# A change to a kernel

A Trainium2 kernel in raw Bass for eight cores. Each change is traced through the code before it is run; then its result is given, and at the end why.

## The kernel

This version passes the check below. Parts that the changes do not touch are left out, as marked.

~~~python
from contextlib import ExitStack
import numpy as np
import concourse.mybir as mybir
F32 = mybir.dt.float32
F32R = mybir.dt.float32r
ACT = mybir.ActivationFunctionType
ALU = mybir.AluOpType
AX_X = mybir.AxisListType.X
P = 128
NCORES = 8
BATCH, TOK, D = 4, 256, 128
SHARES = NCORES // BATCH
QT = TOK // P
KEYS, CTX = 64, 96
H = 16
HD0, HD1 = 8, 64
HP = H // 2
NT0 = H // 4
FF = 512
FK = FF // P
EPS = 1e-5
SCALE0, SCALE1 = HD0 ** -0.5, HD1 ** -0.5
BANK = 512
RING = 7
ACT_ROWS = (0,)
WARM = 9
R = 32
V0C, V1C = HD0 + 1, HD1 + 1
PHASES = ["sa0", "ca0", "ff0", "sa1", "ca1", "ff1"]
def offsets(cols):
    out, at = {}, 0
    for name, n in cols.items():
        out[name] = at
        at += n
    return out, at
VEC_COLS = {"ident": P, **{f"g{n}": 1 for n in range(6)}, **{f"b{n}": 1 for n in range(6)},
            "bq": 1, "bk": 1, "bk_part": NT0, "part": NT0, "cbq": 1, "cbk": 1, "b1m": FK, "bp": 2 * FK,
            "mask": H, "bv": 1, "cbv": 1, "one_hot": NT0}
VEC_AT, VEC_N = offsets(VEC_COLS)
ROWS = ["bo0", "cbo0", "b2m", "bo1", "bo2", "bf"]
WA_AT, WA_N = offsets({"wq0": P, "wk0": P, "wv0": P})
WB_AT, WB_N = offsets({"wo0": P, "cwq0": P, "cwo0": P, "w1": FF, "w2": FF})
WC_AT, WC_N = offsets({"wq1": H * HD1, "wk1": H * HD1, "wv1": H * HD1})
WD_AT, WD_N = offsets({"wo1": H * HD1, "wo2": H * HD1, "wp": 2 * FF, "wf": FF})
ORDER = """
sa0: ln ln nm nm T pre: hot sa0: T pre: hot hot sa0: q0 k0 v0 v0 b0 b0 c0 b0 e0 b0 pv0 c0 b0 e0 b0 pv0 o0 c0 b0 pre: ck0 sa0: e0 b0 pv0 o0 c0 e0 pv0 o0 pre: cv1 sa0: o0 oT ca0: ln ln sa0: oT wo0 ca0: nm sa0: wo0 pre: ck1 ca0: up nm T pre: hot ca0: T up q0c q0c n0 n0 pre: qk ca0: x0 s0 a0 x0 pre: hot hot hot ca0: a0 pvc0 pre: hot ca0: pvc0 o0 o0 ff0: ln ca0: oT oT ff0: ln nm ca0: wo0 wo0 pre: g1 ff0: nm up T T w1 up w1 sa1: ln ff0: w1 sa1: ln nm nm ff0: w1 w2 pre: qk hot sa1: T T split split t1 t1 up v1 v1 b1 b1 t1 v1 t1 b1 mc v1 b1 c1 c1 c1 up c1 pv1 mc pv1 c1 c1 c1 c1 pv1 o1 pv1 o1 o1 wo1 ca1: ln sa1: o1 ca1: nm up sa1: wo1 wo1 wo1 pre: vw ca1: T s1 s1 pre: hot ca1: s1 nr nr s1 pT pre: hot hot ca1: pT nr pre: hot ca1: pvc1 nr pT pT ff1: ln ca1: pvc1 pvc1 pvc1 pre: hot hot ff1: nm up pre: hot hot hot ff1: T wp wp wp wp w2
"""
def schedule():
    out, counts, phase = [], {}, None
    for token in ORDER.split():
        if token.endswith(":"):
            phase = token[:-1]
            continue
        i = counts.get((token, phase), 0)
        counts[token, phase] = i + 1
        out.append((token, phase, i))
    return out
SCHEDULE = schedule()
NE = 9
EXPS = [(s, k) for s in SCHEDULE if s[0] in ("e0", "c1", "pT", "s0") for k in range({"e0": 4, "s0": 4}.get(s[0], 1))]
def reader(step):
    kind, ph, i = step
    return {"e0": ("pv0", ph, i), "c1": ("pv1", ph, i // 2), "pT": ("pvc1", ph, i), "s0": ("pvc0", ph, 1)}[kind]
assert all(SCHEDULE.index(("nm", ph, i)) < SCHEDULE.index((kind, ph, i)) for kind, ph, i in SCHEDULE if kind == "up")
assert all(SCHEDULE.index(reader(old[0])) < SCHEDULE.index(new[0]) for old, new in zip(EXPS, EXPS[NE:]))
assert SCHEDULE.index(("s0", "ca0", 0)) < SCHEDULE.index(("a0", "ca0", 0)) < SCHEDULE.index(("x0", "ca0", 1))
class Tally:
    def __init__(self, **incs):
        self.start, self.incs, n = {}, incs, 0
        for s in SCHEDULE:
            self.start[s] = n
            n += incs.get(s[0], 0)
    def at(self, step, k=None):
        return self.start[step] + (self.incs[step[0]] if k is None else k)
class Ring:
    def __init__(self, size, **uses):
        self.use, per_bank, n = {}, [0] * size, 0
        for s in SCHEDULE:
            for k in range(uses.get(s[0], 0)):
                per_bank[n % size] += 1
                self.use[s, k] = (n % size, per_bank[n % size])
                n += 1
            if s[0] == "hot":
                self.use[s, 0] = (n % size, per_bank[n % size] + 1)
def build(nc, x_in, ctx_in, wa_in, wb_in, wc_in, wd_in, kv0_in, kv1_in, vec_in, rows_in, out):
    ln_n = Tally(ln=3)
    rstd_n = Tally(ln=1)
    z_n = Tally(nm=1)
    hi_n = Tally(q0=1, k0=1, q0c=1, t1=1, wp=1)
    banks = Ring(RING, T=1, v0=1, q0=1, k0=1, b0=2, c0=4, pv0=1, o0=1, oT=1, wo0=1, ck0=1, ck1=1, cv1=1, g1=2, vw=2, q0c=1, mc=1,
                 pvc0=1, n0=2, x0=1, s0=4, w1=1, qk=2, t1=1, v1=1, b1=2, c1=1, pv1=1, o1=1, s1=1, pT=1, wp=1)
    s1_nth = {step: n for n, step in enumerate(s for s in SCHEDULE if s[0] == "s1")}
    slot_of = {(*s, k): n % NE for n, (s, k) in enumerate(EXPS)}
    ctx = ExitStack()
    with ctx:
        def sb(name, shape, dt=F32):
            return ctx.enter_context(nc.sbuf_tensor(name, shape, dt))
        def sem(name):
            return ctx.enter_context(nc.semaphore(name))
        wa, wb, wc, wd = sb("wa", [P, WA_N]), sb("wb", [P, WB_N]), sb("wc", [P, WC_N]), sb("wd", [P, WD_N])
        kv0, kv1 = sb("kv0", [CTX, 2 * D]), sb("kv1", [P, 3, H * HD1])
        vec, rows = sb("vec", [P, VEC_N]), sb("rows", [P, len(ROWS), D])
        ct = sb("ct", [CTX, 2, KEYS])
        identr = sb("identr", [P, P], F32R)
        select_row = sb("select_row", [P, NT0, P], F32R)
        x, xb, z = sb("x", [P, QT, D]), sb("xb", [P, QT, D]), sb("z", [P, QT, D])
        stats, mv, ve, rstd = sb("stats", [P, QT, 6]), sb("mv", [P, QT, 2]), sb("ve", [P, QT]), sb("rstd", [P, QT])
        minus_half = sb("minus_half", [P, 1])
        h = sb("h", [P, TOK])
        qf, qh, kf = sb("qf", [P, TOK]), sb("qh", [P, TOK], F32R), sb("kf", [P, TOK])
        kp, kph = sb("kp", [P, NT0, TOK]), sb("kph", [P, NT0, TOK], F32R)
        mx0 = sb("mx0", [P, QT, NT0, 4], F32R)
        v32 = sb("v32", [P, QT, H, R])
        sums0 = sb("sums0", [P, NT0, TOK])
        rden0 = sb("rden0", [P, 2, H])
        on0, onT0 = sb("on0", [P, QT, H, HD0]), sb("onT0", [P, TOK])
        kc, kx, kxh = sb("kc", [P, KEYS]), sb("kx", [P, H, KEYS]), sb("kxh", [P, H, KEYS], F32R)
        maskx = sb("maskx", [P, H, KEYS], F32R)
        mxc, augc = sb("mxc", [P, QT, H, HD0], F32R), sb("augc", [P, TOK], F32R)
        vb0 = sb("vb0", [P, HP, R])
        qc, qch = sb("qc", [P, TOK]), sb("qch", [P, TOK], F32R)
        kb1 = sb("kb1", [P, HP, P])
        g1 = sb("g1", [P, H * KEYS])
        vb1, vw = sb("vb1", [P, HP, P]), sb("vw", [P, HP, P])
        rsum, rrow = sb("rsum", [P, 4, 4]), sb("rrow", [P, 4, 4])
        mxq = sb("mxq", [P, 4, 4])
        less = kp
        pq = v32[:].rearrange("p t h r -> p (t h r)").rearrange("p (n c) -> p n c", n=NT0)
        wvh, wvl = sb("wvh", [P, H * HD1], F32R), sb("wvl", [P, H * HD1], F32R)
        hh, hl = sb("hh", [P, TOK], F32R), sb("hl", [P, TOK], F32R)
# ... lines 131 to 136 left out
        gT = sb("gT", [P, FK, TOK])
        onT1 = gT[:].rearrange("p k t -> p (k t)").rearrange("p (w q) -> p w q", w=HP)
        ge = sb("ge", [P, FK, P])
        blank = sb("blank", [P, BANK], F32R)
        unused = sb("unused", [P, 5])
        probs = sb("probs", [P, NE, BANK])
        bank = [ctx.enter_context(nc.psum_tensor(f"bank{i}", [P, BANK], F32)) for i in range(RING + 1)]
        sums = bank[RING]
        x_loaded, vec_loaded, rows_loaded = sem("x_loaded"), sem("vec_loaded"), sem("rows_loaded")
        wa_loaded = sem("wa_loaded")
        wb_loaded, wc_loaded, wd_loaded = sem("wb_loaded"), sem("wc_loaded"), sem("wd_loaded")
        ctx_loaded, kv1_loaded = sem("ctx_loaded"), sem("kv1_loaded")
        stored = sem("stored")
        bank_full = [sem(f"bank_full{i}") for i in range(RING)]
        bank_taken = [sem(f"bank_taken{i}") for i in range(RING)]
        sums_full = sem("sums_full")
        half_set, blank_zeroed = sem("half_set"), sem("blank_zeroed")
        ident_set = sem("ident_set")
        mx1_zeroed, kb1_zeroed = sem("mx1_zeroed"), sem("kb1_zeroed")
        v32_made, v65_made = sem("v32_made"), sem("v65_made")
        vb0_made, vb1_zeroed, select_row_set, kx_set = sem("vb0_made"), sem("vb1_zeroed"), sem("select_row_set"), sem("kx_set")
        kp_set, kph_set = sem("kp_set"), sem("kph_set")
        kc_set, mxc_zeroed, first_scores = sem("kc_set"), sem("mxc_zeroed"), sem("first_scores")
        ln_step, rstd_set, z_set = sem("ln_step"), sem("rstd_set"), sem("z_set")
        xb_set, x_set = sem("xb_set"), sem("x_set")
        hi_set, h_split, wv_split = sem("hi_set"), sem("h_split"), sem("wv_split")
        mxq_set, pq_set = sem("mxq_set"), sem("pq_set")
        first_probs = sem("first_probs")
        row_step, row_normed, last_row_normed = sem("row_step"), sem("row_normed"), sem("last_row_normed")
        norm_step = sem("norm_step")
        def v(name, i=0, n=1):
            at = VEC_AT[name] + i
            return vec[:, at:at + n]
        def w(name, a, b):
            tile, at = next((t, o) for t, o in ((wa, WA_AT), (wb, WB_AT), (wc, WC_AT), (wd, WD_AT)) if name in o)
            return tile[:, at[name] + a:at[name] + b]
        def spread(ap, n):
            return ap.unsqueeze(len(ap.shape)).broadcast_to([*ap.shape, n])
        def tile(t):
            return slice(t * P, (t + 1) * P)
        def taken(step, k=0):
            s, n = banks.use[step, k]
            return bank_taken[s], n
        def rows_at(i):
            return 2 * (i + 1) - sum(k <= i for k in ACT_ROWS)
        ident = v("ident", 0, P)
        own_tiles = {"sa0": QT, "ca0": QT, "ff0": QT, "sa1": 1, "ca1": 1, "ff1": 1}
# ... lines 184 to 187 left out
        def updated(ph, t):
            return taken(("wo0", ph, t)) if ph in ("sa0", "ca0") else (x_set, x_nth[ph, t])
        block = ctx.enter_context(nc.Block())
        @block.sync
        def _(sp):
# ... lines 193 to 201 left out
            sp.dma_start(wd[:], wd_in).then_inc(wd_loaded, 16)
            sp.wait_ge(*updated("ff1", 0))
            sp.dma_start(out, x[:, 0, :]).then_inc(stored, 16)
            sp.wait_ge(stored, 16)
        @block.tensor
        def _(pe):
            def free(step, k=0):
                s, n = banks.use[step, k]
                if n > 1:
                    pe.wait_ge(bank_taken[s], n - 1)
                return bank[s], bank_full[s]
            def three(dst, a, b, start=True, stop=True):
                for n, (p, q) in enumerate(((0, 0), (0, 1), (1, 0))):
                    ins = pe.matmul(dst, a[p], b[q], start=start and n == 0, stop=stop and n == 2)
                return ins
            def residual(ph, t, dst):
                pe.wait_ge(xb_set, xb_nth[ph, t])
                pe.matmul(dst, ident, xb[:, t, :], start=t == 0 or ph in ("sa0", "ca0"), stop=False, skip_group_check=True)
# ... lines 220 to 223 left out
            for step in SCHEDULE:
                kind, ph, i = step
                if kind == "T":
                    pe.wait_ge(z_set, z_n.at(("nm", ph, i)))
                    ps, full = free(step)
                    pe.transpose(ps[:, 0:P], z[:, i, :], ident).then_inc(full, 1)
                elif kind in ("q0", "k0"):
# ... lines 231 to 233 left out
                    pe.matmul(ps[:, 0:TOK], w("w" + kind, 0, P), h[:], start=True, stop=True).then_inc(full, 1)
                elif kind == "v0":
                    pe.wait_ge(*taken(("T", ph, QT - 1)))
                    pe.wait_ge(wa_loaded, 16)
                    ps, full = free(step)
                    pe.matmul(ps[:, 0:D], h[:, tile(i)], w("wv0", 0, D), start=True, stop=True).then_inc(full, 1)
                elif kind == "b0":
                    n, half = divmod(i, 2)
                    pe.wait_ge(hi_set, max(hi_n.at(("q0", ph, 0)), hi_n.at(("k0", ph, 0))))
                    if n:
                        pe.wait_ge(kph_set, n)
                    two = [free(step, k) for k in range(2)]
                    for q in range(QT):
                        for g, (ps, full) in enumerate(two):
                            r = R * (2 * half + g)
                            ins = pe.matmul(ps[:, q * TOK:(q + 1) * TOK], qh[r:r + R, tile(q)], kph[r:r + R, n, :],
                                            start=True, stop=True, tile_position=(r, 0))
                            if q == QT - 1:
                                ins.then_inc(full, 1)
                elif kind == "c0":
                    pe.wait_ge(*taken(("q0", ph, 0)))
                    pe.wait_ge(kp_set, i + 1)
                    four = [free(step, g) for g in range(4)]
                    for k in range(QT):
                        for g, (ps, _) in enumerate(four):
                            r = slice(R * g, R * g + R)
                            pe.matmul(ps[:, k * TOK:(k + 1) * TOK], kp[r, i, tile(k)], qf[r, :], start=k == 0, stop=False,
                                      tile_position=(R * g, 0), skip_group_check=True)
                elif kind == "e0":
                    if i == 0:
                        pe.wait_ge(ident_set, 1)
                    for g in range(4):
                        pe.wait_ge(*taken(("b0", ph, 2 * i + g // 2), g % 2))
                        b, _ = banks.use[("c0", ph, i), g]
                        for q in range(QT):
                            ins = pe.matmul(bank[b][:].rearrange("p (k q) -> p k q", k=QT)[:, :, tile(q)],
                                            mx0[:, q, i, g:g + 1].broadcast_to([P, P]),
                                            identr[:].unsqueeze(1).broadcast_to([P, QT, P]), start=False, stop=True, skip_group_check=True)
                        ins.then_inc(bank_full[b], 1)
                elif kind == "pv0":
                    pe.wait_ge(*taken(("c0", ph, i), 3))
                    if i == 0:
                        pe.wait_ge(*taken(("v0", ph, QT - 1)))
                    ps, full = free(step)
                    for k in range(QT):
                        for g in range(4):
                            slot = slot_of["e0", ph, i, g]
                            ins = pe.matmul(ps[R * g:R * g + R, 0:TOK], v32[:, k, 4 * g + i, :], probs[:, slot, k * TOK:(k + 1) * TOK],
                                            start=k == 0, stop=k == QT - 1, tile_position=(0, R * g))
                    ins.then_inc(full, 1)
                elif kind == "pvc0":
                    pe.wait_ge(*taken(("s0", ph, 0), 3) if i else (first_probs, 1))
                    pe.wait_ge(*taken(("ck0", "pre", 0)))
                    ps, full = free(step)
                    for half in range(2):
                        for pp in range(4):
                            pair = 4 * half + pp
                            at = pair % 2 * TOK + i * P
                            ins = pe.matmul(ps[R * pp:R * pp + R, tile(half)], vb0[:, pair, :], probs[:, slot_of["s0", ph, 0, pair // 2], at:at + P],
                                            start=True, stop=True, tile_position=(0, R * pp))
                    ins.then_inc(full, 1)
                elif kind == "o0":
                    pe.wait_ge(*taken(("pv0" if ph == "sa0" else "pvc0", ph, i)))
                    ps, full = free(step)
                    for q in range(QT):
                        ins = pe.transpose(ps[:, tile(q)], sums0[:, i, tile(q)], ident)
                    ins.then_inc(full, 1)
                elif kind == "oT":
                    pe.wait_ge(*taken(("o0", ph, NT0 - 1 if ph == "sa0" else i)))
                    ps, full = free(step)
                    pe.transpose(ps[:, 0:P], on0[:, i].rearrange("p h d -> p (h d)"), ident).then_inc(full, 1)
                elif kind == "wo0":
                    ps, full = free(step)
                    residual(ph, i, ps[:, 0:D])
                    pe.wait_ge(*taken(("oT", ph, i)))
                    pe.wait_ge(wb_loaded, 16)
                    pe.matmul(ps[:, 0:D], onT0[:, tile(i)], w("wo0" if ph == "sa0" else "cwo0", 0, D), start=False, stop=True,
                              skip_group_check=True).then_inc(full, 1)
                elif kind == "ck0":
                    pe.wait_ge(ctx_loaded, 48)
# ... lines 314 to 330 left out
                elif kind == "vw":
                    pe.wait_ge(*taken(("cv1", "pre", 0)))
                    pe.wait_ge(wd_loaded, 16)
                    for k in range(2):
# ... lines 335 to 339 left out
                elif kind == "g1":
                    pe.wait_ge(*taken(("ck1", "pre", 0)))
                    for k in range(2):
                        ps, full = free(step, k)
# ... lines 344 to 350 left out
                elif kind == "n0":
                    pe.wait_ge(hi_set, hi_n.at(("q0c", ph, i)))
                    pe.wait_ge(kx_set, 3)
                    for k in range(2):
                        ps, full = free(step, k)
                        pe.matmul(ps[:], qch[:, tile(i)], kxh[:].rearrange("p h k -> p (h k)")[:, k * BANK:(k + 1) * BANK], start=True, stop=True).then_inc(full, 1)
                elif kind == "s0":
                    pe.wait_ge(*taken(("q0c", ph, QT - 1)))
                    four = [free(step, g) for g in range(4)]
                    for j in range(2):
# ... lines 361 to 364 left out
                elif kind == "x0":
                    pe.wait_ge(*taken(("n0", ph, i), 1))
                    ps, full = free(step)
                    pe.matmul(ps[:, 0:P], mxc[:, i].rearrange("p h d -> p (h d)"), identr[:], start=True, stop=True).then_inc(full, 1)
                elif kind == "a0":
                    pe.wait_ge(*taken(("x0", ph, i)))
                    for j in range(2):
                        for g in range(4):
# ... lines 373 to 377 left out
                            if j == 1:
                                ins.then_inc(bank_full[b] if i == QT - 1 else first_scores, 1)
                elif kind == "mc":
                    pe.wait_ge(*taken(("b1", ph, 2 * i + 1), 1))
                    ps, full = free(step)
                    for n in range(4):
                        ins = pe.matmul(ps[:, tile(n)], mx1[:, i, n, :], identr[:], start=True, stop=True)
                    ins.then_inc(full, 1)
                elif kind == "s1":
                    ps, full = free(step)
                    pe.wait_ge(*taken(("T", ph, 0)))
                    pe.wait_ge(*taken(("g1", "pre", 0), i // 2))
                    pe.matmul(ps[:, 0:TOK], h[:, 0:P], g1[:, i * TOK:(i + 1) * TOK], start=True, stop=True).then_inc(full, 1)
                elif kind == "pT":
                    n = s1_nth["s1", ph, i]
# ... lines 393 to 401 left out
                elif kind == "w1":
                    pe.wait_ge(*taken(("T", ph, QT - 1)))
                    ps, full = free(step)
                    pe.matmul(ps[:, 0:TOK], w("w1", i * P, i * P + P), h[:], start=True, stop=True).then_inc(full, 1)
                elif kind == "w2":
                    tiles, name, source = (QT, "w2", "w1") if ph == "ff0" else (1, "wf", "wp")
# ... lines 408 to 425 left out
                elif kind == "t1":
                    pe.wait_ge(*taken(("T", ph, 0)))
                    pe.wait_ge(*taken(("qk", "pre", i // 2), 1))
                    ps, full = free(step)
                    for n in range(4):
                        ins = pe.matmul(ps[:, tile(n)], wqk[:, 4 * i + n, :], h[:, 0:P], start=True, stop=True)
                    ins.then_inc(full, 1)
                elif kind == "v1":
# ... lines 434 to 436 left out
                    ps, full = free(step)
                    three(ps[:], [a[:, tile(t)] for a in (hh, hl)], [a[:, half * BANK:(half + 1) * BANK] for a in (wvh, wvl)]).then_inc(full, 1)
                elif kind == "b1":
                    pe.wait_ge(hi_set, hi_n.at(("t1", ph, i)))
                    pe.wait_ge(h_split, 2 * QT)
                    for k in range(2):
# ... lines 443 to 446 left out
                elif kind == "c1":
                    n, t = divmod(i, QT)
                    pe.wait_ge(select_row_set, 1)
                    pe.wait_ge(*taken(("t1", ph, n)))
                    pe.wait_ge(*taken(("mc", ph, n // 2)))
                    ps, full = free(step)
                    three(ps[:], (hh[:, tile(t)], hl[:, tile(t)]), [a[:, 4 * n:4 * n + 4, :].rearrange("p n q -> p (n q)") for a in (th, tl)], stop=False)
                    pe.matmul(ps[:], select_row[:, n, :], aug1[:, n // 2, :], start=False, stop=True).then_inc(full, 1)
                elif kind == "pv1":
                    ps, full = free(step)
                    pe.wait_ge(*taken(("c1", ph, 2 * i + 1)))
                    if i == 0:
                        pe.wait_ge(*taken(("v1", ph, 3)))
                    for n in range(4):
                        for t in range(QT):
                            ins = pe.matmul(ps[:, n * V1C:(n + 1) * V1C], probs[:, slot_of["c1", ph, QT * i + t, 0], tile(n)], v65[:, t, 4 * i + n, :],
                                            start=t == 0, stop=t == QT - 1)
                    ins.then_inc(full, 1)
                elif kind == "pvc1":
                    if i == 0:
                        residual(ph, 0, sums[:, 0:D])
                    pe.wait_ge(*taken(("pT", ph, i)))
                    pe.wait_ge(*taken(("vw", "pre", 0), i // 2))
                    for pp in range(2):
                        ins = pe.matmul(sums[:, 0:D], probs[:, slot_of["pT", ph, i, 0], tile(pp)], vw[:, 2 * i + pp, :], start=False, stop=i == 3 and pp == 1,
# ... lines 472 to 474 left out
                elif kind == "o1":
                    pe.wait_ge(*taken(("pv1", ph, i)))
                    ps, full = free(step)
                    for pp in range(2):
                        ins = pe.transpose(ps[:, tile(pp)], on1[:, 4 * i + 2 * pp:4 * i + 2 * pp + 2, :].rearrange("p h d -> p (h d)"), ident)
                    ins.then_inc(full, 1)
                elif kind == "wo1":
                    if i == 0:
                        pe.wait_ge(*updated("ff0", QT - 1))
                        residual(ph, 0, sums[:, 0:D])
                    pe.wait_ge(*taken(("o1", ph, i)))
                    pe.wait_ge(wd_loaded, 16)
                    for k in (2 * i, 2 * i + 1):
# ... lines 488 to 496 left out
                        ins = pe.matmul(ps[:, tile(n)], w("wp", a, a + P), h[:, 0:P], start=True, stop=True)
                    ins.then_inc(full, 1)
        @block.scalar
        def _(act):
            def filled(step, k=0):
                s, n = banks.use[step, k]
                act.wait_ge(bank_full[s], n)
                return bank[s], bank_taken[s]
            def load_table(func, n):
                act.activation(unused[:, n:n + 1], unused[:, 4:5], func)
            act.dma_start(vec[:], vec_in).then_inc(vec_loaded, 16)
            act.wait_ge(half_set, 2)
            load_table(ACT.Exp, 0)
            act.wait_ge(vec_loaded, 16)
            act.activation(identr[:], ident, ACT.Copy).then_inc(ident_set, 1)
            for step in SCHEDULE:
                kind, ph, i = step
                if kind == "v0":
                    ps, done = filled(step)
                    act.wait_ge(v32_made, 2)
                    act.activation(v32[:, i, :, 0:HD0], ps[:, 0:D].rearrange("p (h d) -> p h d", h=H), ACT.Copy).then_inc(done, 1)
                elif kind == "q0":
                    ps, _ = filled(step)
                    act.activation(qh[:], ps[:, 0:TOK], ACT.Identity, bias=v("bq")).then_inc(hi_set, 1)
                elif kind == "k0":
                    ps, done = filled(step)
                    act.activation(kph[:, 0, :], ps[:, 0:TOK], ACT.Identity, bias=v("bk_part"), scale=v("part")).then_inc(hi_set, 1)
                    act.activation(kf[:], ps[:, 0:TOK], ACT.Identity, bias=v("bk")).then_inc(done, 1)
                elif kind == "e0":
                    for g in range(4):
                        ps, done = filled(("c0", ph, i), g)
                        act.activation(probs[:, slot_of[(*step, g)], :], ps[:], ACT.Exp, scale=SCALE0).then_inc(done, 1)
                elif kind == "c1":
                    ps, done = filled(step)
                    act.activation(probs[:, slot_of[(*step, 0)], :], ps[:], ACT.Exp, scale=SCALE1).then_inc(done, 1)
                elif kind == "s1":
                    n = s1_nth[step]
                    if i in ACT_ROWS:
                        ps, done = filled(step)
                        act.wait_ge(mxq_set, n + 1)
                        for g in range(4):
                            keys = slice(g * KEYS, (g + 1) * KEYS)
                            ins = act.activation(pq[:, n, keys], ps[:, keys], ACT.Exp, bias=mxq[:, n, g:g + 1], accum_out=rsum[:, i, g:g + 1])
                        ins.then_inc(done, 1)
                        continue
                    act.wait_ge(*taken(step))
                    act.activation(pq[:, n, :], less[:, n, :], ACT.Exp).then_inc(pq_set, 1)
                elif kind == "x0":
                    ps, done = filled(step)
                    act.activation(augc[:, tile(i)], ps[:, 0:P], ACT.Copy).then_inc(done, 1)
                elif kind == "a0":
                    for g in range(4):
# ... lines 549 to 553 left out
                        src, dst = (t.rearrange("p (j q) -> p j q", j=2)[:, :, tile(i)] for t in (bank[s][:], probs[:, slot_of["s0", ph, 0, g], :]))
# ... lines 555 to 559 left out
                elif kind == "pT":
                    ps, done = filled(step)
                    act.activation(probs[:, slot_of[(*step, 0)], 0:TOK], ps[:, 0:TOK], ACT.Copy).then_inc(done, 1)
                    if (ph, i) == ("ca1", 3):
                        load_table(ACT.Gelu, 2)
                elif kind in ("pv0", "pvc0"):
                    ps, done = filled(step)
                    act.activation(sums0[:, i, :], ps[:, 0:TOK], ACT.Copy).then_inc(done, 1)
                elif kind == "oT":
                    ps, done = filled(step)
                    act.activation(onT0[:, tile(i)], ps[:, 0:P], ACT.Identity, bias=v("bv" if ph == "sa0" else "cbv")).then_inc(done, 1)
                    if (ph, i) == ("ca0", QT - 1):
                        load_table(ACT.Gelu, 1)
                elif kind == "o1":
                    ps, done = filled(step)
                    act.activation(onT1[:, 2 * i:2 * i + 2, :].rearrange("p w q -> p (w q)"), ps[:, 0:2 * P], ACT.Copy).then_inc(done, 1)
                elif kind == "ck0":
                    ps, done = filled(step)
# ... lines 578 to 580 left out
                    act.activation(vb0[0:KEYS, :, 0:HD0], val[0:KEYS, :, 0, :], ACT.Copy)
                    act.activation(vb0[KEYS:P, :, V0C:V0C + HD0], val[KEYS:P, :, 1, :], ACT.Copy).then_inc(done, 1)
                elif kind == "ck1":
                    act.wait_ge(kb1_zeroed, 1)
                    ps, done = filled(step)
                    src = ps[:].rearrange("p (w k) -> p w k", w=HP)
                    act.activation(kb1[0:KEYS, :, 0:KEYS], src[0:KEYS], ACT.Copy)
                    act.activation(kb1[KEYS:P, :, KEYS:P], src[KEYS:P], ACT.Copy).then_inc(done, 1)
                elif kind == "cv1":
                    act.wait_ge(vb1_zeroed, 1)
                    ps, done = filled(step)
                    src = ps[:].rearrange("p (w k) -> p w k", w=HP)
                    act.activation(vb1[0:KEYS, :, 0:KEYS], src[0:KEYS], ACT.Copy)
                    act.activation(vb1[KEYS:P, :, KEYS:P], src[KEYS:P], ACT.Copy).then_inc(done, 1)
                elif kind in ("g1", "vw"):
                    dst = g1[:] if kind == "g1" else vw[:].rearrange("p w d -> p (w d)")
                    for k in range(2):
                        ps, done = filled(step, k)
                        act.activation(dst[:, k * BANK:(k + 1) * BANK], ps[:], ACT.Copy, scale=SCALE1 if kind == "g1" else 1.0).then_inc(done, 1)
                elif kind == "q0c":
                    ps, _ = filled(step)
# ... lines 602 to 604 left out
                elif kind == "mc":
                    ps, done = filled(step)
                    act.activation(aug1[:, i, :], ps[:], ACT.Copy).then_inc(done, 1)
                elif kind == "w1":
                    ps, done = filled(step)
# ... lines 610 to 612 left out
                elif kind == "qk":
                    for g in range(2):
                        ps, done = filled(step, g)
                        dst = wqk[:, 8 * i:8 * i + 8, :].rearrange("p (n g) d -> p n g d", g=2)[:, :, g, :]
                        act.activation(dst, ps[:].rearrange("p (n d) -> p n d", n=4), ACT.Copy).then_inc(done, 1)
                elif kind == "t1":
                    ps, _ = filled(step)
                    act.activation(th[:, 4 * i:4 * i + 4, :].rearrange("p n q -> p (n q)"), ps[:], ACT.Copy).then_inc(hi_set, 1)
                elif kind == "v1":
                    t, half = divmod(i, 2)
                    ps, done = filled(step)
                    act.wait_ge(v65_made, 1)
                    act.activation(v65[:, t, half * HP:(half + 1) * HP, 0:HD1], ps[:].rearrange("p (h d) -> p h d", h=HP), ACT.Copy).then_inc(done, 1)
                elif kind == "wp":
                    ps, _ = filled(step)
                    act.activation(ge[:, i, :], ps[:, P:2 * P], ACT.Gelu, bias=v("bp", FK + i)).then_inc(hi_set, 1)
        @block.vector
        def _(dve):
            def filled(step, k=0):
                s, n = banks.use[step, k]
                dve.wait_ge(bank_full[s], n)
                return bank[s], bank_taken[s]
            def residual(ph, t):
                if ph == "sa0":
                    dve.wait_ge(x_loaded, 16)
                    return x[:, t, :]
                before = PHASES[PHASES.index(ph) - 1]
                if before in ("sa0", "ca0"):
                    return filled(("wo0", before, t))[0][:, 0:D]
                dve.wait_ge(sums_full, sums_nth[before])
                return sums[:, tile(t)]
            normed = 0
            def normalise(dst, values, sums, inverse, width):
                nonlocal normed
                dve.reciprocal(inverse, sums).then_inc(norm_step, 1)
                normed += 1
                dve.wait_ge(norm_step, normed)
                return dve.tensor_tensor(dst, values, spread(inverse, width), ALU.mult)
            dve.memset(blank[:].bitcast(F32), 0.0).then_inc(blank_zeroed, 1)
            for step in SCHEDULE:
                kind, ph, i = step
                if kind == "ln":
                    dve.bn_stats(stats[:, i, :], residual(ph, i)).then_inc(ln_step, 1)
                    dve.wait_ge(ln_step, ln_n.at(step, 1))
                    dve.bn_aggr(mv[:, i, :], stats[:, i, :]).then_inc(ln_step, 1)
                    dve.wait_ge(ln_step, ln_n.at(step, 2))
                    dve.tensor_scalar(ve[:, i:i + 1], mv[:, i, 1:2], EPS, None, ALU.add).then_inc(ln_step, 1)
                elif kind == "nm":
                    dve.wait_ge(rstd_set, rstd_n.at(("ln", ph, i)))
                    dve.tensor_scalar(z[:, i, :], residual(ph, i), mv[:, i, 0:1], rstd[:, i:i + 1], ALU.subtract, ALU.mult).then_inc(z_set, 1)
                elif kind == "q0":
                    ps, done = filled(step)
                    dve.wait_ge(hi_set, hi_n.at(step))
                    dve.tensor_scalar(qf[:], ps[:, 0:TOK], v("bq"), None, ALU.add).then_inc(done, 1)
                elif kind == "b0":
                    n, half = divmod(i, 2)
                    for g in range(2):
                        ps, done = filled(step, g)
                        dve.tensor_reduce(mx0[:, :, n, 2 * half + g], ps[:].rearrange("p (q k) -> p q k", q=QT), AX_X, ALU.max,
                                          negate=True).then_inc(done, 1)
                elif kind == "o0":
                    ps, done = filled(step)
                    if ph == "sa0":
                        o = ps[:, 0:TOK].rearrange("p (q g c) -> p q g c", q=QT, g=4)
                        dst, inverse = on0[:].rearrange("p t (g j) d -> p t g j d", j=NT0)[:, :, :, i, :], rden0[:, i % 2, 0:8].rearrange("p (q g) -> p q g", q=QT)
                        normalise(dst, o[..., 0:HD0], o[..., HD0], inverse, HD0).then_inc(done, 1)
                    else:
                        o = ps[:, 0:TOK].rearrange("p (n c) -> p n c", c=R)[:, :, 0:2 * V0C].rearrange("p n (g c) -> p n g c", g=2)
                        dst = on0[:, i].rearrange("p (w g) d -> p w g d", g=2)
                        normalise(dst, o[..., 0:HD0], o[..., HD0], rden0[:, i].rearrange("p (w g) -> p w g", g=2), HD0).then_inc(done, 1)
                elif kind == "up":
                    before = PHASES[PHASES.index(ph) - 1]
                    dve.tensor_copy(x[:, i, :], residual(ph, i)).then_inc(updated(before, i)[0], 1)
                elif kind == "w2" and ph == "ff1":
                    dve.wait_ge(sums_full, sums_nth[ph])
                    dve.tensor_copy(x[:, 0, :], sums[:, 0:D]).then_inc(x_set, 1)
                elif kind == "T":
# ... lines 690 to 692 left out
                elif kind == "n0":
                    dve.wait_ge(mxc_zeroed, 1)
                    for k in range(2):
                        ps, done = filled(step, k)
                        dve.tensor_reduce(mxc[:, i, k * HP:(k + 1) * HP, 0], ps[:].rearrange("p (h k) -> p h k", h=HP), AX_X, ALU.max, negate=True).then_inc(done, 1)
                elif kind == "s1":
                    n = s1_nth[step]
                    ps, done = filled(step)
                    src = ps[:, 0:TOK].rearrange("p (h k) -> p h k", h=4)
                    if i in ACT_ROWS:
                        dve.tensor_reduce(mxq[:, n, :], src, AX_X, ALU.max, negate=True).then_inc(mxq_set, 1)
                        continue
                    dve.tensor_reduce(mxq[:, n, :], src, AX_X, ALU.max).then_inc(mxq_set, 1)
                    dve.wait_ge(mxq_set, n + 1)
                    dve.tensor_tensor(less[:, n, :].rearrange("p (h k) -> p h k", h=4), src, spread(mxq[:, n, :], KEYS), ALU.subtract).then_inc(done, 1)
                elif kind == "nr":
                    n = s1_nth["s1", ph, i]
                    p = pq[:, n, :].rearrange("p (h k) -> p h k", h=4)
                    if i in ACT_ROWS:
                        dve.wait_ge(*taken(("s1", ph, i)))
                    else:
                        dve.wait_ge(pq_set, n + 1 - sum(k < i for k in ACT_ROWS))
                        dve.tensor_reduce(rsum[:, i, :], p, AX_X, ALU.add).then_inc(row_step, 1)
                        dve.wait_ge(row_step, rows_at(i) - 1)
                    dve.reciprocal(rrow[:, i, :], rsum[:, i, :]).then_inc(row_step, 1)
# ... lines 718 to 720 left out
                elif kind == "b1":
                    dve.wait_ge(mx1_zeroed, 1)
                    for g in range(2):
                        ps, done = filled(step, g)
# ... lines 725 to 745 left out
        def _(pool):
            def pow_of(ph, i):
                pool.wait_ge(ln_step, ln_n.at(("ln", ph, i)))
                pool.tensor_tensor(rstd[:, i:i + 1], ve[:, i:i + 1], minus_half[:], ALU.pow).then_inc(rstd_set, 1)
            def add_bias(ph, t):
                if ph == "sa0":
                    pool.wait_ge(rows_loaded, 16)
                else:
                    pool.wait_ge(*updated(PHASES[PHASES.index(ph) - 1], t))
                pool.tensor_tensor(xb[:, t, :], x[:, t, :], rows[:, PHASES.index(ph), :], ALU.add).then_inc(xb_set, 1)
# ... lines 756 to 762 left out
            for ph in PHASES:
                for i in range(1 if ph in ("ca1", "ff1") else QT):
                    pow_of(ph, i)
                if ph == "sa0":
                    pool.wait_ge(vec_loaded, 16)
                    pool.wait_ge(*taken(("k0", ph, 0)))
                    for n in range(NT0):
                        pool.tensor_tensor(kp[:, n, :], kf[:], spread(v("part", n)[:, 0], TOK), ALU.mult).then_inc(kp_set, 1)
# ... lines 771 to 775 left out
                    for g in range(2):
                        r = slice(64 * g, 64 * g + 64)
                        pool.memset(vb0[r, :, g * V0C + HD0:(g + 1) * V0C], 1.0).then_inc(vb0_made, 1)
                        pool.wait_ge(vb0_made, 2 + g)
                    pool.memset(kb1[:], 0.0).then_inc(kb1_zeroed, 1)
                    pool.memset(vb1[:], 0.0).then_inc(vb1_zeroed, 1)
                    pool.memset(mx1[:].bitcast(F32), 0.0).then_inc(mx1_zeroed, 1)
                    pool.memset(v65[:, :, :, HD1:V1C], 1.0).then_inc(v65_made, 1)
                for t in range(own_tiles[ph]):
                    add_bias(ph, t)
                if ph == "sa0":
                    pool.tensor_copy(select_row[:], spread(v("one_hot", 0, NT0), P)).then_inc(select_row_set, 1)
                    mask = spread(v("mask", 0, H), KEYS)
                    pool.tensor_copy(maskx[:], mask).then_inc(kx_set, 1)
                    pool.wait_ge(kc_set, 1)
                    pool.tensor_tensor(kx[:], kc[:].unsqueeze(1).broadcast_to([P, H, KEYS]), mask, ALU.mult).then_inc(kx_set, 1)
                    pool.wait_ge(kx_set, 2)
                    pool.tensor_copy(kxh[:], kx[:]).then_inc(kx_set, 1)
# ... lines 794 to 803 left out
def kernel(**inputs):
# ... lines 805 to 807 left out
    def turned(name):
        return a[name].T
    def by_rows(m):
        n = m.shape[0] // P
        return m.reshape(n, P, -1).transpose(1, 0, 2).reshape(P, -1)
    def cols(name):
        return a[name].reshape(-1, P).T
    def joined(*parts):
        return np.ascontiguousarray(np.concatenate(parts, axis=1).astype(np.float32, copy=False))
# ... lines 817 to 847 left out
    t = {k: nc.dram_tensor(k, m.shape, F32, kind="ExternalInput").ap() for k, m in maps[0].items()}
    out = nc.dram_tensor("out", (P, D), F32, kind="ExternalOutput").ap()
# ... lines 850 to 853 left out
~~~

## The check

Each version is built for the chip and then run in the instruction-level simulator with its race detector on. The run must end, and the outputs must be finite and agree with the reference within bounds. A version can fail by a data race, a semaphore race, a deadlock, NaN or inf, wrong values, a read of memory that it has not written, or a refusal by the build. The simulator fills memory that was never written with NaN and refuses most reads of bytes that still belong to an earlier tile.

## Change 1, to the kernel above

~~~diff
--- before.py
+++ after.py
@@ -43,7 +43,7 @@
 WC_AT, WC_N = offsets({"wq1": H * HD1, "wk1": H * HD1, "wv1": H * HD1})
 WD_AT, WD_N = offsets({"wo1": H * HD1, "wo2": H * HD1, "wp": 2 * FF, "wf": FF})
 ORDER = """
-sa0: ln ln nm nm T pre: hot sa0: T pre: hot hot sa0: q0 k0 v0 v0 b0 b0 c0 b0 e0 b0 pv0 c0 b0 e0 b0 pv0 o0 c0 b0 pre: ck0 sa0: e0 b0 pv0 o0 c0 e0 pv0 o0 pre: cv1 sa0: o0 oT ca0: ln ln sa0: oT wo0 ca0: nm sa0: wo0 pre: ck1 ca0: up nm T pre: hot ca0: T up q0c q0c n0 n0 pre: qk ca0: x0 s0 a0 x0 pre: hot hot hot ca0: a0 pvc0 pre: hot ca0: pvc0 o0 o0 ff0: ln ca0: oT oT ff0: ln nm ca0: wo0 wo0 pre: g1 ff0: nm up T T w1 up w1 sa1: ln ff0: w1 sa1: ln nm nm ff0: w1 w2 pre: qk hot sa1: T T split split t1 t1 up v1 v1 b1 b1 t1 v1 t1 b1 mc v1 b1 c1 c1 c1 up c1 pv1 mc pv1 c1 c1 c1 c1 pv1 o1 pv1 o1 o1 wo1 ca1: ln sa1: o1 ca1: nm up sa1: wo1 wo1 wo1 pre: vw ca1: T s1 s1 pre: hot ca1: s1 nr nr s1 pT pre: hot hot ca1: pT nr pre: hot ca1: pvc1 nr pT pT ff1: ln ca1: pvc1 pvc1 pvc1 pre: hot hot ff1: nm up pre: hot hot hot ff1: T wp wp wp wp w2
+sa0: ln ln nm nm T pre: hot sa0: T pre: hot hot sa0: q0 k0 v0 v0 b0 b0 c0 b0 m0 e0 b0 pv0 c0 b0 m0 e0 b0 pv0 o0 c0 b0 pre: ck0 sa0: m0 e0 b0 pv0 o0 c0 m0 e0 pv0 o0 pre: cv1 sa0: o0 oT ca0: ln ln sa0: oT wo0 ca0: nm sa0: wo0 pre: ck1 ca0: up nm T pre: hot ca0: T up q0c q0c n0 n0 pre: qk ca0: x0 s0 a0 x0 pre: hot hot hot ca0: a0 pvc0 pre: hot ca0: pvc0 o0 o0 ff0: ln ca0: oT oT ff0: ln nm ca0: wo0 wo0 pre: g1 ff0: nm up T T w1 up w1 sa1: ln ff0: w1 sa1: ln nm nm ff0: w1 w2 pre: qk hot sa1: T T split split t1 t1 up v1 v1 b1 b1 t1 v1 t1 b1 mc v1 b1 c1 c1 c1 up c1 pv1 mc pv1 c1 c1 c1 c1 pv1 o1 pv1 o1 o1 wo1 ca1: ln sa1: o1 ca1: nm up sa1: wo1 wo1 wo1 pre: vw ca1: T s1 s1 pre: hot ca1: s1 nr nr s1 pT pre: hot hot ca1: pT nr pre: hot ca1: pvc1 nr pT pT ff1: ln ca1: pvc1 pvc1 pvc1 pre: hot hot ff1: nm up pre: hot hot hot ff1: T wp wp wp wp w2
 """
 def schedule():
     out, counts, phase = [], {}, None
@@ -87,7 +87,7 @@
     rstd_n = Tally(ln=1)
     z_n = Tally(nm=1)
     hi_n = Tally(q0=1, k0=1, q0c=1, t1=1, wp=1)
-    banks = Ring(RING, T=1, v0=1, q0=1, k0=1, b0=2, c0=4, pv0=1, o0=1, oT=1, wo0=1, ck0=1, ck1=1, cv1=1, g1=2, vw=2, q0c=1, mc=1,
+    banks = Ring(RING, T=1, v0=1, q0=1, k0=1, b0=2, m0=1, c0=4, pv0=1, o0=1, oT=1, wo0=1, ck0=1, ck1=1, cv1=1, g1=2, vw=2, q0c=1, mc=1,
                  pvc0=1, n0=2, x0=1, s0=4, w1=1, qk=2, t1=1, v1=1, b1=2, c1=1, pv1=1, o1=1, s1=1, pT=1, wp=1)
     s1_nth = {step: n for n, step in enumerate(s for s in SCHEDULE if s[0] == "s1")}
     slot_of = {(*s, k): n % NE for n, (s, k) in enumerate(EXPS)}
@@ -109,7 +109,8 @@
         h = sb("h", [P, TOK])
         qf, qh, kf = sb("qf", [P, TOK]), sb("qh", [P, TOK], F32R), sb("kf", [P, TOK])
         kp, kph = sb("kp", [P, NT0, TOK]), sb("kph", [P, NT0, TOK], F32R)
-        mx0 = sb("mx0", [P, QT, NT0, 4], F32R)
+        mx0 = sb("mx0", [P, QT, NT0, P], F32R)
+        ones, aug0 = sb("ones", [P, P], F32R), sb("aug0", [P, NT0, TOK], F32R)
         v32 = sb("v32", [P, QT, H, R])
         sums0 = sb("sums0", [P, NT0, TOK])
         rden0 = sb("rden0", [P, 2, H])
@@ -152,7 +153,8 @@
         sums_full = sem("sums_full")
         half_set, blank_zeroed = sem("half_set"), sem("blank_zeroed")
         ident_set = sem("ident_set")
-        mx1_zeroed, kb1_zeroed = sem("mx1_zeroed"), sem("kb1_zeroed")
+        ones_set = sem("ones_set")
+        mx0_zeroed, mx1_zeroed, kb1_zeroed = sem("mx0_zeroed"), sem("mx1_zeroed"), sem("kb1_zeroed")
         v32_made, v65_made = sem("v32_made"), sem("v65_made")
         vb0_made, vb1_zeroed, select_row_set, kx_set = sem("vb0_made"), sem("vb1_zeroed"), sem("select_row_set"), sem("kx_set")
         kp_set, kph_set = sem("kp_set"), sem("kph_set")
@@ -250,6 +252,14 @@
                                             start=True, stop=True, tile_position=(r, 0))
                             if q == QT - 1:
                                 ins.then_inc(full, 1)
+                elif kind == "m0":
+                    pe.wait_ge(*taken(("b0", ph, 2 * i + 1), 1))
+                    if i == 0:
+                        pe.wait_ge(ident_set, 1)
+                    ps, full = free(step)
+                    for q in range(QT):
+                        ins = pe.matmul(ps[:, tile(q)], mx0[:, q, i, :], identr[:], start=True, stop=True)
+                    ins.then_inc(full, 1)
                 elif kind == "c0":
                     pe.wait_ge(*taken(("q0", ph, 0)))
                     pe.wait_ge(kp_set, i + 1)
@@ -260,16 +270,17 @@
                             pe.matmul(ps[:, k * TOK:(k + 1) * TOK], kp[r, i, tile(k)], qf[r, :], start=k == 0, stop=False,
                                       tile_position=(R * g, 0), skip_group_check=True)
                 elif kind == "e0":
+                    pe.wait_ge(*taken(("m0", ph, i)))
                     if i == 0:
-                        pe.wait_ge(ident_set, 1)
-                    for g in range(4):
-                        pe.wait_ge(*taken(("b0", ph, 2 * i + g // 2), g % 2))
-                        b, _ = banks.use[("c0", ph, i), g]
-                        for q in range(QT):
-                            ins = pe.matmul(bank[b][:].rearrange("p (k q) -> p k q", k=QT)[:, :, tile(q)],
-                                            mx0[:, q, i, g:g + 1].broadcast_to([P, P]),
-                                            identr[:].unsqueeze(1).broadcast_to([P, QT, P]), start=False, stop=True, skip_group_check=True)
-                        ins.then_inc(bank_full[b], 1)
+                        pe.wait_ge(ones_set, 1)
+                    for k in range(QT):
+                        for g in range(4):
+                            r = slice(R * g, R * g + R)
+                            b, _ = banks.use[("c0", ph, i), g]
+                            ins = pe.matmul(bank[b][:, k * TOK:(k + 1) * TOK], ones[r, :], aug0[r, i, :], start=False, stop=True,
+                                            tile_position=(R * g, 0), skip_group_check=True)
+                            if k == QT - 1:
+                                ins.then_inc(bank_full[b], 1)
                 elif kind == "pv0":
                     pe.wait_ge(*taken(("c0", ph, i), 3))
                     if i == 0:
@@ -522,6 +533,9 @@
                     ps, done = filled(step)
                     act.activation(kph[:, 0, :], ps[:, 0:TOK], ACT.Identity, bias=v("bk_part"), scale=v("part")).then_inc(hi_set, 1)
                     act.activation(kf[:], ps[:, 0:TOK], ACT.Identity, bias=v("bk")).then_inc(done, 1)
+                elif kind == "m0":
+                    ps, done = filled(step)
+                    act.activation(aug0[:, i, :], ps[:, 0:TOK], ACT.Copy).then_inc(done, 1)
                 elif kind == "e0":
                     for g in range(4):
                         ps, done = filled(("c0", ph, i), g)
@@ -649,6 +663,8 @@
                 dve.wait_ge(norm_step, normed)
                 return dve.tensor_tensor(dst, values, spread(inverse, width), ALU.mult)
             dve.memset(blank[:].bitcast(F32), 0.0).then_inc(blank_zeroed, 1)
+            dve.memset(mx0[:].bitcast(F32), 0.0).then_inc(mx0_zeroed, 1)
+            dve.memset(ones[:].bitcast(F32), 1.0).then_inc(ones_set, 1)
             for step in SCHEDULE:
                 kind, ph, i = step
                 if kind == "ln":
@@ -665,10 +681,12 @@
                     dve.wait_ge(hi_set, hi_n.at(step))
                     dve.tensor_scalar(qf[:], ps[:, 0:TOK], v("bq"), None, ALU.add).then_inc(done, 1)
                 elif kind == "b0":
+                    if i == 0:
+                        dve.wait_ge(mx0_zeroed, 1)
                     n, half = divmod(i, 2)
                     for g in range(2):
                         ps, done = filled(step, g)
-                        dve.tensor_reduce(mx0[:, :, n, 2 * half + g], ps[:].rearrange("p (q k) -> p q k", q=QT), AX_X, ALU.max,
+                        dve.tensor_reduce(mx0[:, :, n, R * (2 * half + g)], ps[:].rearrange("p (q k) -> p q k", q=QT), AX_X, ALU.max,
                                           negate=True).then_inc(done, 1)
                 elif kind == "o0":
                     ps, done = filled(step)
~~~

### Trace

1. The hunks in order.
   - ORDER: four `m0` tokens in phase `sa0`, one before each `e0`.
   - `Ring(... m0=1 ...)`: one PSUM bank use per `m0`, which renumbers all later uses.
   - SBUF: `mx0` goes from [P,2,4,4] to [P,2,4,128]; `ones` [P,128] and `aug0` [P,4,256] are new, all F32R.
   - Semaphores `ones_set` and `mx0_zeroed` are new.
   - PE `m0`: two matmuls of `mx0[:, q, i, :]` by `identr` into one bank.
   - PE `e0`: waits for `m0` to be taken, then does row-tiled matmuls of `ones[r, :]` by `aug0[r, i, :]` onto the c0 banks. The per-g wait on `b0` is gone and the `ident_set` wait moves to `m0`.
   - ACT `m0`: copies PSUM to `aug0[:, i, :]` and increments `done`.
   - DVE: memsets of `mx0` and `ones`, a wait on `mx0_zeroed` at `b0` 0, and reduce output column `R * (2 * half + g)`.

2. Do the new tokens keep the indices sound? In `sa0` the order is b0(0) b0(1) c0(0) b0(2) m0(0) e0(0) b0(3) pv0(0) c0(1) b0(4) m0(1) e0(1) b0(5) pv0(1) o0(0) c0(2) b0(6) ck0 m0(2) e0(2) b0(7) pv0(2) o0(1) c0(3) m0(3) e0(3). `m0` i waits on `("b0", ph, 2 * i + 1), 1`, that is b0 1, 3, 5, 7. Each is issued before its `m0`. The top-level asserts concern nm/up, EXPS readers and s0/a0/x0, whose relative order is unchanged.

3. Ring numbering, from n=0: T 0, T 1, q0 2, k0 3, v0 4, v0 5, b0(0) 6-7, b0(1) 8-9, c0(0) 10-13, b0(2) 14-15, m0(0) 16, b0(3) 17-18, pv0(0) 19, c0(1) 20-23, b0(4) 24-25, m0(1) 26, b0(5) 27-28, pv0(1) 29, o0(0) 30, c0(2) 31-34, b0(6) 35-36, ck0 37, m0(2) 38. `hot` does not advance n.

4. First trip, i=0. c0(0) holds banks 3,4,5,6, and b0(2) takes 0 and 1. m0(0) is use 16, bank 2, the third use there after q0 (2) and b0(1) k=1 (9). `free` waits `bank_taken[2] >= 2`. q0 is taken by DVE's `tensor_scalar(qf...)` and b0(1) by DVE's reduce, neither of which needs e0. The group c0+b0+m0 occupies 4+2+1 = 7 banks, exactly RING, so this trip proceeds.

5. Trip i=1. c0(1) is 20-23, banks 6,0,1,2; b0(4) is 24-25, banks 3,4; m0(1) is 26, bank 5. Bank 5's uses are 5, 12, 19, 26, so the wait is for 3: v0(1), c0(0) g=2, and pv0(0). ACT takes pv0(0) after its e0(0) work. No cycle here.

6. Trip i=2: does `ck0`, which stands between c0(2) and m0(2), still leave a bank? c0(2) holds 31-34, banks 3,4,5,6. b0(6) takes 0 and 1, ck0 37 takes bank 2, and m0(2) is 38, with 38 mod 7 = 3, the same bank as c0(2) g=0. Bank 3's uses are 3 (k0), 10 (c0(0) g=0), 17 (b0(3) k=0), 24 (b0(4) k=0), 31 (c0(2) g=0), 38 (m0(2)). So m0(2) is use 6 and `free(step)` emits `pe.wait_ge(bank_taken[3], 5)`.

7. Who can bring `bank_taken[3]` to 5? k0 gives one by ACT's `kf` activation, c0(0) one by ACT's exp, and b0(3) and b0(4) one each by DVE reduces: 4. The fifth belongs to c0(2) g=0, given only by ACT's e0(2), `act.activation(probs[...], ps[:], ACT.Exp, ...).then_inc(done, 1)`. That follows `filled(("c0", ph, i), g)`, a wait for `bank_full[3] >= 5`.
   The c0 branch itself increments nothing. The fifth `bank_full[3]` comes from PE's e0(2), `if k == QT - 1: ins.then_inc(bank_full[b], 1)`, which stands after m0(2) in the PE stream. PE stops at m0(2)'s wait, so e0(2) is never issued.
   ACT also meets its own `filled(m0 2)` first, `bank_full[3] >= 6`, which cannot come either. This is a closed cycle of PE with itself and ACT.

8. Could a different increment reach `bank_taken[3]`? Later users of bank 3 are PE-driven and lie behind the stopped stream. ck0's own PE lines are partly left out, but its use is bank 2 and the ACT side increments that bank's `done`. In the passing code c0+b0+ck0 was 4+2+1 = 7 and e0 claimed no bank; the new m0 makes it eight live claims on seven banks.

9. Would anything stop it earlier? Growth in SBUF is 3968 B for `mx0`, 512 B for `ones`, and 4096 B for `aug0`: 8576 B per partition. Summing the printed tensors with plausible sizes for the hidden ones (`wqk`, `th`, `tl`, `v65`, `mx1`, `aug1`, `on1` among them) gives about 200 KiB after the change, under the 208 KiB usable. Lines 131 to 136 are left out, so the exact total cannot be formed.

10. Operand legality. The e0 matmul reads `ones[r, :]` and `aug0[r, i, :]` at the same start partition 32g, K=32, N=256, with the output inside one 2 KiB bank. `tile_position=(R * g, 0)` agrees with those starts, and each g has its own bank, so different row tiles do not share a bank. `m0` writes 2 x 128 fp32 columns. F32R buffers filled through `.bitcast(F32)` memsets match the form of `blank`, and 1.0 has no mantissa bits to lose.

11. Who writes before the first read? DVE zeroes all of `mx0`, waits on `mx0_zeroed` before b0(0), and writes columns 0, 32, 64, 96. PE's m0 waits for b0's taken count, which follows that wait. Its second-last b0 reduces precede the awaited one in DVE's FIFO queue. `ones` is guarded by `ones_set`, and `aug0` by m0's taken count. The transposed maxima land on row 32g with zeros on the other 31 rows of the tile, so the sum over `ones` gives the negated maximum for each query. The algebra is right, and no race is seen up to m0(2).

12. Weighing: the arithmetic and ordering of the new path hold for i=0 and i=1. The bank budget fails at i=2 on every schedule, because each queue's order is fixed by SCHEDULE. The only earlier risk is a refusal by the build for space, which the sum does not support. The forecast is that PE stops at m0(2), waiting for `bank_taken[3] >= 5`, and the kernel hangs.

Verdict before the run: it deadlocks (chance of passing: 2 in 100).

### Result

The version deadlocked.

~~~text
DeadlockException: Deadlock detected!
simulate(): machine quiescent with 61 timeline(s) still parked — deadlock:
  core 0 I-1215: parked on SemWait { wait: SyncWait { sync_type: semaphore, id: 114, ant_name: Some("bank_full4"), wait_mode: sem_ge_imm, wait_value: Some(6), wait_reg: None }, receive_overhead_ns: 7 }
  core 0 I-1502: parked on SemWait { wait: SyncWait { sync_type: semaphore, id: 143, ant_name: Some("ln_step"), wait_mode: sem_ge_imm, wait_value: Some(9), wait_reg: None }, receive_overhead_ns: 35 }
[cut]
~~~

## Trying a fix

Steps 6 and 7 found it. In the cut message, `bank_full4` at 6 is DVE's wait for b0(7) k=0, use 39, behind PE's stopped m0(2). `ln_step` at 9 is Pool's wait for ca0's first `ln`. Moving `ck0` behind e0(2) gives m0(2) bank 2.

~~~diff
--- before.py
+++ after.py
@@ -44,5 +44,5 @@
 WD_AT, WD_N = offsets({"wo1": H * HD1, "wo2": H * HD1, "wp": 2 * FF, "wf": FF})
 ORDER = """
-sa0: ln ln nm nm T pre: hot sa0: T pre: hot hot sa0: q0 k0 v0 v0 b0 b0 c0 b0 m0 e0 b0 pv0 c0 b0 m0 e0 b0 pv0 o0 c0 b0 pre: ck0 sa0: m0 e0 b0 pv0 o0 c0 m0 e0 pv0 o0 pre: cv1 sa0: o0 oT ca0: ln ln sa0: oT wo0 ca0: nm sa0: wo0 pre: ck1 ca0: up nm T pre: hot ca0: T up q0c q0c n0 n0 pre: qk ca0: x0 s0 a0 x0 pre: hot hot hot ca0: a0 pvc0 pre: hot ca0: pvc0 o0 o0 ff0: ln ca0: oT oT ff0: ln nm ca0: wo0 wo0 pre: g1 ff0: nm up T T w1 up w1 sa1: ln ff0: w1 sa1: ln nm nm ff0: w1 w2 pre: qk hot sa1: T T split split t1 t1 up v1 v1 b1 b1 t1 v1 t1 b1 mc v1 b1 c1 c1 c1 up c1 pv1 mc pv1 c1 c1 c1 c1 pv1 o1 pv1 o1 o1 wo1 ca1: ln sa1: o1 ca1: nm up sa1: wo1 wo1 wo1 pre: vw ca1: T s1 s1 pre: hot ca1: s1 nr nr s1 pT pre: hot hot ca1: pT nr pre: hot ca1: pvc1 nr pT pT ff1: ln ca1: pvc1 pvc1 pvc1 pre: hot hot ff1: nm up pre: hot hot hot ff1: T wp wp wp wp w2
+sa0: ln ln nm nm T pre: hot sa0: T pre: hot hot sa0: q0 k0 v0 v0 b0 b0 c0 b0 m0 e0 b0 pv0 c0 b0 m0 e0 b0 pv0 o0 c0 b0 m0 e0 pre: ck0 sa0: b0 pv0 o0 c0 m0 e0 pv0 o0 pre: cv1 sa0: o0 oT ca0: ln ln sa0: oT wo0 ca0: nm sa0: wo0 pre: ck1 ca0: up nm T pre: hot ca0: T up q0c q0c n0 n0 pre: qk ca0: x0 s0 a0 x0 pre: hot hot hot ca0: a0 pvc0 pre: hot ca0: pvc0 o0 o0 ff0: ln ca0: oT oT ff0: ln nm ca0: wo0 wo0 pre: g1 ff0: nm up T T w1 up w1 sa1: ln ff0: w1 sa1: ln nm nm ff0: w1 w2 pre: qk hot sa1: T T split split t1 t1 up v1 v1 b1 b1 t1 v1 t1 b1 mc v1 b1 c1 c1 c1 up c1 pv1 mc pv1 c1 c1 c1 c1 pv1 o1 pv1 o1 o1 wo1 ca1: ln sa1: o1 ca1: nm up sa1: wo1 wo1 wo1 pre: vw ca1: T s1 s1 pre: hot ca1: s1 nr nr s1 pT pre: hot hot ca1: pT nr pre: hot ca1: pvc1 nr pT pT ff1: ln ca1: pvc1 pvc1 pvc1 pre: hot hot ff1: nm up pre: hot hot hot ff1: T wp wp wp wp w2
 """
 def schedule():
~~~

m0(2) becomes use 37 in bank 2, last held by o0(0), which DVE releases without e0(2). ck0 becomes use 38 in bank 3, released by ACT's e0(2), now ahead of it. m0(3) follows b0(7) in bank 5, and every later use is numbered as before. New risks are ck0's left-out lines on its shifted place, and a race or wrong value in the last trips that the hang hid. Both look small. Chance of passing: 88 in 100.

The patched version passed the check.

The run confirms that moving `ck0` behind the third `e0` ends the deadlock, and that no race or wrong value was hidden behind it; the patched version was not run on a chip. The patch cures the fault and keeps the whole change. It gives up `ck0` as PE work ahead of the third `m0`. The printed rounds show no second place to mend, but the first three still fill all seven banks from `c0` through `m0`; in the last, `b0` stands ahead of `c0`, and `c0` and `m0` claim five.

## Why change 1 failed

The deciding rule is the code's own: `Ring` hands out banks in fixed rotation, and `free` makes PE wait for a bank's previous use. A bank claimed by `c0` is not released until `e0` has run on the same queue, so at most three further uses may stand between them. Before the change `b0` and `ck0` took exactly those three in the third round, and `e0` claimed no bank. A chip would hang too, since the semaphore count is unreachable; this was not run.

The trace in hindsight. The forecast of a deadlock was right, and steps 6 and 7 decided it.

Step 8 is false in "eight live claims on seven banks". Uses 31 to 38 are eight ring uses, but DVE can release the `b0` pair and ACT the `ck0` bank. Only the four `c0` banks are stuck, and the fixed rotation returns to one of them.

Step 9 guessed "about 200 KiB" from left-out shapes. The results settle the fit but not the figure: the failing version was already simulated, and the patched version passes with the same allocations. The pass also supports steps 10 and 11 in the simulator, though it settles nothing about the chip.

To carry over. When a step gains a use in a round-robin PSUM ring, number the uses between a bank's claim and the step that allows its release. If the rotation returns to that bank before the releasing step on the same queue, the kernel deadlocks.
